# A change to a kernel

A Trainium2 kernel in raw Bass. Each change is traced through the code before it is run; then its result is given, and at the end why.

## The inputs

From the reference program:

~~~python
kernel_name = 'mk_conv_seq_d4_conv_nchw256_r2_b2a622'
~~~

The reference program's inputs, by name, type and shape:

~~~text
x: float32 [4, 128, 32, 32]
L0_conv_Wq: float32 [32, 128]
L0_conv_Wk: float32 [32, 128]
L0_conv_Wv: float32 [32, 128]
L0_conv_Wp: float32 [128, 32]
L1_conv_w1: float32 [32, 128]
L1_conv_bn1_g: float32 [32]
L1_conv_bn1_b: float32 [32]
L1_conv_bn1_m: float32 [32]
L1_conv_bn1_v: float32 [32]
L1_conv_woff: float32 [27, 32, 3, 3]
L1_conv_boff: float32 [27]
L1_conv_w2: float32 [32, 32, 3, 3]
L1_conv_dcn_b: float32 [32]
L1_conv_bn2_g: float32 [32]
L1_conv_bn2_b: float32 [32]
L1_conv_bn2_m: float32 [32]
L1_conv_bn2_v: float32 [32]
L1_conv_w3: float32 [128, 32]
L1_conv_bn3_g: float32 [128]
L1_conv_bn3_b: float32 [128]
L1_conv_bn3_m: float32 [128]
L1_conv_bn3_v: float32 [128]
L2_conv_wq: float32 [16, 128]
L2_conv_bq: float32 [16]
L2_conv_wk: float32 [16, 128]
L2_conv_bk: float32 [16]
L2_conv_wv: float32 [128, 128]
L2_conv_bv: float32 [128]
L2_conv_gamma: float32 [1, 128, 1, 1]
L3_conv_gn_w: float32 [128]
L3_conv_gn_b: float32 [128]
L3_conv_Wq: float32 [128, 128]
L3_conv_bq: float32 [128]
L3_conv_Wk: float32 [128, 128]
L3_conv_bk: float32 [128]
L3_conv_Wv: float32 [128, 128]
L3_conv_bv: float32 [128]
L3_conv_Wp: float32 [128, 128]
L3_conv_bp: float32 [128]
~~~

## The kernel

This version passes the check below. Parts that the changes do not touch are left out, as marked.

~~~python
import numpy as np
import concourse.bass as bass
from concourse import mybir
from contextlib import ExitStack
BATCH, C, H, W = 4, 128, 32, 32
N = H * W
P = 128
TILES = N // P
ROWS = P // W
HALF = 512
R = 32
QK2 = C // 8
TAPS = 9
CORNERS = 4
GROUP = C // 32
EPS = 1e-5
CELLS = H + 1
# ... lines 18 to 21 left out
OFFS = 3 * TAPS
# ... lines 23 to 42 left out
def build(nc, x_dram, weights_dram, out_dram):
# ... lines 44 to 48 left out
    with ctx:
        def sb(name, shape, dt=fp32):
            return ctx.enter_context(nc.sbuf_tensor(name, shape, dt))
        def sem(name):
            return ctx.enter_context(nc.semaphore(name))
        tables = [nc.dram_tensor(f"cell_table{n}", (TABLE, CORNERS * R), fp32).ap() for n in range(2)]
        wts = sb("wts", [P, WIDTH])
        def wt(name, rows=P):
            a, b = AT[name]
            return wts[0:rows, a:b]
# ... lines 59 to 70 left out
        inv = sb("inv", [P, TILES])
        oT = sb("oT", [P, TILES, C])
# ... lines 73 to 76 left out
        bn_s = sb("bn_s", [P, 3])
        bn_t = sb("bn_t", [P, 3])
        cells = sb("cells", [P, CELLS, CELLS])
        tabS = sb("tabS", [P, BATCH, TCHUNKS, P])
        x3s = y = cells[:, :, :].rearrange("p a b -> p (a b)")[:, 0:N]
        offs4 = h2_full = x2_sum = sb("offs4_h2_full_x2_sum", [P, N])
        probsT = sb("probsT", [P, N])
        at = 0
        coordinates = []
        for width in (OFFS, YX, YX, YX, YX, TAPS, TAPS):
            coordinates.append(probsT[:, at:at + TILES * width].rearrange("p (t k) -> p t k", k=width))
            at += TILES * width
        offs, yx, low, frac, rest, mask, mexp = coordinates
# ... lines 90 to 92 left out
        corner_w = sb("corner_w", [P, BATCH, TILES, TAPS * CORNERS])
        got = sb("got", [P, TILES, TAPS, CORNERS * R])
        weighed = sb("weighed", [P, TAPS, CORNERS * R])
# ... lines 96 to 107 left out
        v3T = sb("v3T", [P, TILES, C])
        u3 = sb("u3", [P, C])
        bvp3 = sb("bvp3", [P, C])
# ... lines 111 to 114 left out
        inv3 = sb("inv3", [P, TILES])
        probs = sb("probs", [P, 2, N])
        d4, inv0 = probs[:, 0, :], probs[:, 1, :]
        o3T = h3[:, :].rearrange("p (t c) -> p t c", c=C)
        def pb(name, width):
            return ctx.enter_context(nc.psum_tensor(name, [P, width], fp32))
        xs, xq, ys, yy = pb("xs", N), pb("xq", N), pb("ys", N), pb("yy", N)
        xo, xp = xq[:, 0:HALF], xq[:, HALF:N]
        yo, yt = yy[:, 0:HALF], yy[:, HALF:N]
# ... lines 124 to 130 left out
        x_ready, q_mm, q_high, q_ready, k_mm, k_high, k_ready, v_mm, v_ready = ({
            n: sem(f"{what}_{n}") for n in (0, 2)} for what in (
            "x_ready",
            "q_mm", "q_high", "q_ready",
            "k_mm", "k_high", "k_ready",
            "v_mm", "v_ready"))
        s_mm, max_done, shift_ready, shift_mm, shift_done, t_mm, exp_done, o_mm = ({
            n: sem(f"{what}_{n}") for n in (0, 2)} for what in (
            "s_mm", "max_done",
# ... lines 140 to 145 stand in the diff
        o4_copied = sem("o4_copied")
        d_mm = sem("d_mm")
        inv0_done = sem("inv0_done")
        inv0_mm = sem("inv0_mm")
        wp_mm = sem("wp_mm")
        x1_ready = sem("x1_ready")
        conv1_mm = sem("conv1_mm")
        cells_done = sem("cells_done")
# ... lines 154 to 159 left out
        corner_ready = sem("corner_ready")
        tab_mm = sem("tab_mm")
        tab_copied = sem("tab_copied")
# ... lines 163 to 193 left out
        inv3_done = sem("inv3_done")
# ... lines 195 to 197 left out
        o3_mm = sem("o3_mm")
        o3_norm = sem("o3_norm")
# ... lines 200 to 205 left out
        def quarter(c, n=1):
            return slice(c * R, (c + n) * R)
        @block.sync
        def _(sp):
# ... lines 210 to 213 left out
            with sp.Fori(0, BATCH // 2) as i:
                for n, table in enumerate(tables):
                    sp.wait_ge(tab_copied, 6 * i + 3 * n + 3)
# ... lines 217 to 233 left out
        def _(pool):
            rows_pair = rows_all[:, :, :].rearrange("p (a n) k -> p a n k", n=2)
            with pool.Fori(0, BATCH // 2) as i:
                for n, table in enumerate(tables):
# ... lines 238 to 242 left out
                    for t in range(TILES):
                        pool.wait_ge(slot_free, 2 * TILES * i + TILES * n + t + 1)
                        pool.sem_inc(pool_go, 1)
                        for k in range(TAPS):
                            at = t * TAPS + k
                            nc.gpsimd.indirect_dma_start(
                                got[:, t, k, :], None, table,
                                bass.IndirectOffsetOnAxis(ap=rows_cur[:, n, at:at + 1], axis=0)).then_inc(got_sem[t], 16)
        @block.tensor
        def _(pe):
# ... lines 253 to 280 left out
            def l0_values_in(i, h):
                for j in range(h * TILES // 2, (h + 1) * TILES // 2):
                    last = nc.tensor.matmul(xo[:, j * R:(j + 1) * R], xcur[:, j * P:(j + 1) * P], wt("wv0"),
# ... lines 284 to 286 left out
            def l0_scores(i, t):
                if t == 0:
                    pe.wait_ge(q_ready[0], i + 1)
# ... lines 290 to 292 left out
                scores(0, i, t, (xs, ys)[t % 2])
# ... lines 294 to 296 left out
            def l0_shifted(i, j):
# ... lines 298 to 302 left out
                shifted_scores(0, i, j, (ys, xs)[j % 2])
            def l0_parts(to, g, v):
                for bank, at in halves(to):
                    for c in range(4):
                        j = g * 4 + c
                        last = nc.tensor.matmul(bank[quarter(c), :], v(j), expT[:, j, at],
                                                start=g == 0, stop=g == TILES // 4 - 1)
                return last
            def l0_denominators(i):
                pe.wait_ge(exp_done[0], TILES * i + TILES - 1)
                l0_parts(ys, 0, lambda j: wt("ones0"))
                pe.wait_ge(exp_done[0], TILES * i + TILES)
                l0_parts(ys, 1, lambda j: wt("ones0")).then_inc(d4_mm, 1)
            def l0_values(i):
                l0_parts(xs, 0, lambda j: vT[:, j, C - R:C])
                l0_parts(xs, 1, lambda j: vT[:, j, C - R:C]).then_inc(o_mm[0], 1)
            def l0_end(i, samples_too):
                pe.wait_ge(d4_copied, i + 1)
                for t in range(TILES):
                    last = nc.tensor.matmul(ys[:, t:t + 1], d4[:, t * P:(t + 1) * P], wt("dsum"), start=True, stop=True)
                last.then_inc(d_mm, 1)
                if samples_too:
                    l1_turn(0, 3, xo)
# ... lines 326 to 328 left out
                for t in range(TILES):
                    last = nc.tensor.matmul(ys[:, t * P:(t + 1) * P], inv[:, t:t + 1].to_broadcast([P, P]), ident,
                                            start=True, stop=True)
                last.then_inc(inv0_mm, 1)
            def l1_conv1(i, h):
                nc.tensor.matmul((yt, yo)[h][:, :], wt("w1"),
                                 xall[:, bass.ds(i, 1), h * HALF:(h + 1) * HALF].rearrange("p b n -> p (b n)"),
                                 start=True, stop=True).then_inc(conv1_mm, 1)
            def l1_offsets(i, h):
                pe.wait_ge(cells_done, 2 * CORNERS * i + 2 * CORNERS)
                for n, (a, b) in enumerate(PLACES):
                    last = nc.tensor.matmul((yt, yo)[h][quarter(n), :], wt("woff")[:, quarter(n)],
# ... lines 341 to 355 stand in the diff
                        rows = P if k < TCHUNKS - 1 else TLAST
                        last = nc.tensor.transpose(bank[0:rows, (k - a) * P:(k - a + 1) * P],
                                                   flat[:, k * P:k * P + rows], ident)
                    last.then_inc(tab_mm, 1)
            def l1_turn(i, t, bank):
                pe.wait_ge(sample_ready, TILES * i + t + 1)
                if t:
                    pe.wait_ge(st_copied, TILES * i + t)
                for g in range(TURNS):
                    last = nc.tensor.transpose(bank[0:TR, g * P:(g + 1) * P], samples[:, t % 2, g * TR:(g + 1) * TR], ident)
                last.then_inc(st_mm, 1)
            def l1_conv2(i, h):
                pe.wait_ge(st_copied, TILES * i + (TILES // 2) * (h + 1))
                bank, at = halves(ys)[h]
                for g in range(TURNS):
                    last = nc.tensor.matmul(bank, wt("w2", TR)[:, g * P:(g + 1) * P], samplesT[:, g, at],
                                            start=g == 0, stop=g == TURNS - 1)
                if h:
                    last.then_inc(w2_mm, 1)
            def l1_conv3(i):
                pe.wait_ge(h2_split, i + 1)
                project(ys, w3_stack[:, :], h2_stack, w3_mm)
            def l2_q(i):
                pe.wait_ge(x_ready[2], i + 1)
                project(ys, wt("wq2"), x2, q_mm[2])
            def l2_k(i):
                project(xq, wt("wk2"), x2, k_mm[2])
            def l2_v(i):
                for j in range(TILES):
                    last = nc.tensor.matmul(xs[:, j * C:(j + 1) * C], x2[:, j * P:(j + 1) * P], wt("wv2"),
                                            start=True, stop=True)
                last.then_inc(v_mm[2], 1)
            def l2_scores(i, t):
                if t == 0:
                    pe.wait_ge(q_ready[2], i + 1)
# ... lines 391 to 399 left out
                shifted_scores(2, i, j, (xs, xq)[j % 2])
            def l2_values(i, t):
                if t == 0:
                    pe.wait_ge(exp_done[2], TILES * i + TILES)
                if t >= 2:
                    pe.wait_ge(o_norm, TILES * i + t - 1)
                weigh_values(2, t, (xo, xp)[t % 2][:, 0:C + 1], C)
            def l2_end(i):
                for t in range(TILES):
                    pe.wait_ge(o_norm, TILES * i + t + 1)
                    last = nc.tensor.transpose(xs[:, t * P:(t + 1) * P], oT[:, t, :], ident)
                last.then_inc(ot_mm, 1)
            def l3_groups(i):
                pe.wait_ge(mom_ready, i + 1)
                nc.tensor.matmul(yo[:, 0:2], wt("gavg"), mom[:, :], start=True, stop=True).then_inc(g_mm, 1)
# ... lines 415 to 417 left out
            def l3_k(i):
                project(ys, wt("wk3"), h3, k3_mm)
            def l3_values_in(i):
                pe.wait_ge(q3_ready, i + 1)
                for j in range(TILES):
                    last = nc.tensor.matmul(yy[:, j * C:(j + 1) * C], h3[:, j * P:(j + 1) * P], u3[:, :],
                                            start=True, stop=True)
                last.then_inc(v3_mm, 1)
            def l3_scores(i, t, pair):
                if t == 0:
                    pe.wait_ge(k3_ready, i + 1)
                for to, at in halves(pair):
                    last = nc.tensor.matmul(to, q3[:, t * P:(t + 1) * P], k3[:, at], start=True, stop=True)
                last.then_inc(s3_mm, 1)
            def l3_turn(i, t, h, bank):
                if h and bank is yt:
# ... lines 434 to 438 left out
                for j in range(TILES // 2):
                    at = (h * TILES // 2 + j) * P
                    last = nc.tensor.transpose(bank[:, j * P:(j + 1) * P], probs[:, t % 2, at:at + P], ident)
                last.then_inc(pt_mm, 1)
            def l3_values(i, t):
                pe.wait_ge(pt_act, TILES * i + t + 1)
                pe.wait_ge(pt_dve, TILES * i + t + 1)
                if t:
                    pe.wait_ge(o3_norm, TILES * i + t)
                for j in range(TILES):
                    last = nc.tensor.matmul(yo[:, 0:C], probsT[:, j * P:(j + 1) * P], v3T[:, j, :],
                                            start=j == 0, stop=j == TILES - 1)
                last.then_inc(o3_mm, 1)
            def l3_end(i):
                pe.wait_ge(o3_norm, TILES * i + TILES)
# ... lines 454 to 460 stand in the diff
                for t in range(TILES):
                    l0_scores(a, t)
                    if t in (3, 4):
                        l0_values_in(a, t - 3)
                    if b is not None and t in (1, 2):
                        l1_conv1(b, t - 1)
                    if b is not None and t == 6:
                        l1_offsets(b, 0)
                if b is not None:
                    l1_offsets(b, 1)
                l0_shift(a)
# ... lines 472 to 480 stand in the diff
                l0_denominators(a)
                if samples_too:
                    l1_turn(0, 1, xo)
                l0_values(a)
                if samples_too:
                    l1_turn(0, 2, xo)
                l0_end(a, samples_too)
                if b is not None:
                    pe.wait_ge(tab_copied, 3 * b + 3)
                if following is not None:
                    l0_project(following)
            def second_loop_step(a, b, c):
                L3, L2, SAMPLES = a is not None, b is not None, c is not None
                score_banks = (ys, ys) if L2 else (ys, xs)
                turn_banks = (yt, yt) if L2 else (yt, xp)
                if L2:
                    l2_q(b)
# ... lines 498 to 503 stand in the diff
                    l3_project(a)
                    if L2:
                        pe.wait_ge(q_ready[2], b + 1)
                    l3_k(a)
                    l3_values_in(a)
                if L2:
                    l2_scores(b, 0)
                if L3:
                    l3_scores(a, 0, ys)
                if L2:
# ... lines 514 to 519 stand in the diff
                        l3_turn(a, t, 0, turn_banks[0])
                    if L2 and t == 3:
                        shift_rows(2, b, xq)
                    if L3 and L2 and t + 1 < TILES:
                        l3_scores(a, t + 1, ys)
                    if L3 and not L2 and t + 2 < TILES:
                        l3_scores(a, t + 2, score_banks[t % 2])
                    if SAMPLES and t > 3:
                        if L3:
                            pe.wait_ge(o3_norm, TILES * a + t)
                        l1_turn(c, t - 4, yo)
                    if L3:
# ... lines 532 to 537 stand in the diff
                                l2_shifted(b, n - 6)
                            else:
                                l2_values(b, n - 14)
                    if SAMPLES and t > 3:
                        pe.wait_ge(st_copied, TILES * c + t - 3)
                    if L3:
                        l3_values(a, t)
                if SAMPLES:
                    l1_turn(c, 4, yt)
                    l1_turn(c, 5, yt)
                if L3:
                    l3_end(a)
                if L2:
                    for n in range(2, TILES):
                        l2_values(b, n)
                        if SAMPLES and n == 2:
                            l1_turn(c, 6, yt)
                            if L3:
                                pe.wait_ge(y_ready, a + 2)
                            l1_conv2(c, 0)
                        if SAMPLES and n == 3:
                            l1_turn(c, 7, yt)
                        if SAMPLES and n == 4:
                            l1_conv2(c, 1)
                        if SAMPLES and n == 6:
# ... lines 563 to 565 left out
            l0_project(0)
            first_loop_step(0, None, 1)
            pe.wait_ge(weights_in, 16)
# ... lines 569 to 592 stand in the diff
            second_loop_step(BATCH - 2, BATCH - 1, None)
            second_loop_step(BATCH - 1, None, None)
        @block.scalar
        def _(act):
            def copy(to, bank):
                return nc.scalar.activation(to, bank, ACT.Copy)
# ... lines 599 to 601 left out
            def shift_copy(L, i, bank):
                act.wait_ge(shift_mm[L], i + 1)
                copy(q_stack[quarter(3), :], bank[quarter(3), :]).then_inc(shift_done[L], 1)
            def l0_project(i):
                act.wait_ge(q_mm[0], i + 1)
                nc.scalar.activation(q_stack[0:3 * R, :], xq[0:3 * R, :], ACT.Copy, scale=float(R) ** -0.5)\
# ... lines 608 to 610 left out
            def l0_values_in(i):
                act.wait_ge(v_mm[0], i + 1)
                copy(vT[:, :, C - R:C], xo[:, 0:TILES * R].rearrange("p (j r) -> p j r", r=R)).then_inc(v_ready[0], 1)
            def l0_end(i):
                act.wait_ge(o_mm[0], i + 1)
# ... lines 616 to 630 stand in the diff
                                     bias=wt("boff")).then_inc(off4_copied, 1)
# ... lines 632 to 639 stand in the diff
                    copy(to, bank[0:rows, 0:(b - a) * P].rearrange("p (k d) -> p k d", d=P)).then_inc(tab_copied, 1)
            def l1_turn(i, t, bank):
                act.wait_ge(st_mm, TILES * i + t + 1)
                copy(samplesT[:, :, t * P:(t + 1) * P],
                     bank[0:TR, 0:TURNS * P].rearrange("p (g n) -> p g n", g=TURNS)).then_inc(st_copied, 1)
            def l1_conv2(i):
                act.wait_ge(w2_mm, i + 1)
                for to in (h2_full, h2_stack):
                    nc.scalar.activation(to[:, :], ys[:, :], ACT.Relu, bias=bn_t[:, 1:2], scale=bn_s[:, 1:2])\
                        .then_inc(h2_high, 1)
            def l1_end(i):
                act.wait_ge(x2_added, i + 1)
                nc.scalar.activation(x2[:, :], x2_sum[:, :], ACT.Relu, bias=bn_t[:, 2:3]).then_inc(x_ready[2], 1)
            def l1_keep(i):
                copy(xall[:, bass.ds(i, 1), :].rearrange("p b n -> p (b n)"), x2[:, :]).then_inc(x2_copied, 1)
            def l2_q(i):
                act.wait_ge(q_mm[2], i + 1)
                nc.scalar.activation(q_stack[0:3 * R, :], ys[0:3 * R, :], ACT.Identity, bias=wt("bq2")[0:3 * R, :])\
                    .then_inc(q_high[2], 1)
            def l2_k(i):
# ... lines 660 to 665 stand in the diff
            def l3_norm(i):
                act.wait_ge(gaff_ready, i + 1)
                nc.scalar.activation(h3[:, :], x3[:, :], ACT.Identity, bias=gbias[:, :], scale=gscale[:, :])\
                    .then_inc(h3_ready, 1)
            def l3_residual(i):
                act.wait_ge(y_out, 16 * i + 16)
                nc.scalar.activation(x3s[:, :], x3[:, :], ACT.Identity, bias=bp3s[:, :], scale=2.0 ** -0.5)\
                    .then_inc(h3_ready, 1)
            def l3_q(i):
                act.wait_ge(q3_mm, i + 1)
                nc.scalar.activation(q3[:, :], yy[:, :], ACT.Identity, bias=bq3s[:, :], scale=float(C) ** -0.5)\
                    .then_inc(q3_ready, 1)
            def l3_k(i):
                act.wait_ge(k3_mm, i + 1)
                nc.scalar.activation(k3[:, :], ys[:, :], ACT.Identity, bias=wt("bk3")).then_inc(k3_ready, 1)
            def l3_exp(i, t, pair):
                act.wait_ge(max3_done, TILES * i + t + 1)
                if t >= 2:
                    act.wait_ge(pt_mm, 2 * TILES * i + 2 * (t - 1))
                nc.scalar.activation(probs[:, t % 2, :], pair[:, :], ACT.Exp, bias=neg_max3[:, t:t + 1],
                                     accum_out=denom3[:, t:t + 1]).then_inc(exp3_done, 1)
# ... lines 687 to 695 stand in the diff
                shift_copy(0, a, xs)
                if b is not None:
                    l1_offsets(b, 1)
                for j in range(TILES):
                    exponentials(0, a, j, (ys, xs)[j % 2])
# ... lines 701 to 707 stand in the diff
                if following is not None:
                    l0_next(following)
                l0_end(a)
                if samples_too:
                    l1_turn(0, 2, xo)
                    l1_turn(0, 3, xo)
                if following is not None:
                    l0_project(following)
            def second_loop_step(a, b, c):
# ... lines 717 to 722 stand in the diff
                    l2_k(b)
                if L3:
# ... lines 725 to 727 left out
                if L2:
                    l1_keep(b)
                if L3:
# ... lines 731 to 736 stand in the diff
                        l1_turn(c, t - 4, yo)
                    if L3:
                        l3_turn(a, t, yt if L2 else xp)
                    if L2 and 3 <= t < 7:
                        exponentials(2, b, 2 * t - 6, xs)
                    if L3 and t + 1 < TILES:
# ... lines 743 to 752 stand in the diff
            act.wait_ge(weights0_in, 16)
            l0_project(0)
# ... lines 755 to 759 left out
            for b in range(2, BATCH):
                act.wait_ge(x_in[b], 16)
# ... lines 762 to 780 stand in the diff
                second_loop_step(i, i + 1, i + 2)
            second_loop_step(BATCH - 2, BATCH - 1, None)
            second_loop_step(BATCH - 1, None, None)
        @block.vector
        def _(dve):
            def low_part(stack, c, bank, n, before, high, done, op=ALU.add):
                dve.wait_ge(high, n)
                nc.vector.scalar_tensor_tensor(stack[quarter(c), :], bank[quarter(c), :], before,
                                               stack[quarter(c), :].bitcast(fp32), op, ALU.subtract).then_inc(done, 1)
# ... lines 790 to 793 left out
            def shift_parts(L, i):
                dve.drain()
                nc.vector.tensor_copy(shift[:, :, 0:1], neg_max[:, :].rearrange("p (t a) -> p t a", a=1))
                dve.drain()
                nc.vector.tensor_tensor(shift[:, :, 1:2], neg_max[:, :].rearrange("p (t a) -> p t a", a=1),
                                        shift[:, :, 0:1], ALU.subtract).then_inc(shift_ready[L], 1)
            def l0_project(i):
                low_part(q_stack, 2, xq, i + 1, float(R) ** -0.5, q_high[0], q_ready[0], ALU.mult)
                low_part(k_stack, 1, yy, i + 1, 0.0, k_high[0], k_ready[0])
            def l0_denominators(i, samples_too):
                dve.wait_ge(d4_mm, i + 1)
                nc.vector.tensor_copy(d4, ys[:, :]).then_inc(d4_copied, 1)
                if samples_too:
                    l1_samples(0, 3)
                dve.wait_ge(d_mm, i + 1)
                nc.vector.reciprocal(inv[:, :], ys[:, 0:TILES]).then_inc(inv0_done, 1)
                if samples_too:
                    l1_samples(0, 4)
            def l0_end(i):
                dve.wait_ge(inv0_mm, i + 1)
                nc.vector.tensor_copy(inv0, ys[:, :])
                dve.drain()
                dve.wait_ge(wp_mm, i + 1)
                nc.vector.tensor_tensor(inv0, xs[:, :], inv0, ALU.mult)
# ... lines 818 to 826 stand in the diff
                                        wt("base").rearrange("p (t k) -> p t k", k=YX), ALU.add)
                dve.drain()
                nc.vector.tensor_scalar(yx[:, :, :], yx[:, :, :], -1.0, float(H), ALU.max, ALU.min)
                dve.drain()
                nc.vector.tensor_scalar(low[:, :, :], yx[:, :, :], 0.5, ROUND, ALU.add, ALU.add)
                dve.drain()
                nc.vector.tensor_scalar(low[:, :, :], low[:, :, :], ROUND, None, ALU.subtract)
                dve.drain()
                nc.vector.scalar_tensor_tensor(rows_all[:, bass.ds(i, 1), :].rearrange("p b (t k) -> p (b t) k", k=TAPS),
                                               low[:, :, 0:TAPS], float(CELLS), low[:, :, TAPS:YX],
                                               ALU.mult, ALU.add).then_inc(rows_ready, 1)
                nc.vector.scalar_tensor_tensor(frac[:, :, :], yx[:, :, :], 1.0, low[:, :, :], ALU.add, ALU.subtract)
                dve.drain()
                nc.vector.tensor_scalar(rest[:, :, :], frac[:, :, :], -1.0, 1.0, ALU.mult, ALU.add)
                dve.wait_ge(mask_exp, i + 1)
                nc.vector.tensor_scalar(mask[:, :, :], mexp[:, :, :], 1.0, None, ALU.add)
                dve.drain()
                nc.vector.reciprocal(mask[:, :, :], mask[:, :, :])
                dve.drain()
                for dy, part in enumerate((rest, frac)):
                    nc.vector.tensor_tensor(wy[:, dy, :, :], part[:, :, 0:TAPS], mask[:, :, :], ALU.mult)
                dve.drain()
                for c in range(CORNERS):
                    part = (rest, frac)[c % 2]
                    to = corner_w[:, bass.ds(i, 1), :, :].rearrange("p b t (k c) -> p (b t k) c", c=CORNERS)[:, :, c]
                    last = nc.vector.tensor_tensor(to.rearrange("p (t k) -> p t k", k=TAPS), wy[:, c // 2, :, :],
                                                   part[:, :, TAPS:YX], ALU.mult)
                last.then_inc(corner_ready, 1)
            def l1_weigh(i, t):
                dve.wait_ge(got_sem[t], 16 * TAPS * (i + 1))
                w = corner_w[:, bass.ds(i, 1), t, :].rearrange("p b k -> p (b k)")
                nc.vector.tensor_tensor(weighed[:, :, :].rearrange("p k (c r) -> p (k c) r", r=R),
                                        got[:, t, :, :].rearrange("p k (c r) -> p (k c) r", r=R),
                                        w.rearrange("p (k a) -> p k a", a=1).to_broadcast([P, TAPS * CORNERS, R]),
                                        ALU.mult).then_inc(slot_free, 1)
                dve.drain()
                if t == TILES - 1:
                    dve.sem_inc(table_free, 1)
            def l1_add(i, t):
# ... lines 866 to 870 left out
                dve.drain()
            def l1_samples(i, t):
                l1_weigh(i, t)
                l1_add(i, t)
            def l1_conv2(i):
                dve.wait_ge(h2_high, 2 * i + 2)
                nc.vector.tensor_tensor(h2_stack[quarter(2, 2), :], h2_full[quarter(2, 2), :],
                                        h2_stack[quarter(2, 2), :].bitcast(fp32), ALU.subtract).then_inc(h2_split, 1)
            def l1_end(i):
                dve.wait_ge(w3_mm, i + 1)
                nc.vector.scalar_tensor_tensor(x2_sum[:, :], ys[:, :], bn_s[:, 2:3],
                                               xall[:, bass.ds(i, 1), :].rearrange("p b n -> p (b n)"),
                                               ALU.mult, ALU.add).then_inc(x2_added, 1)
            def l2_v(i):
                dve.wait_ge(v_mm[2], i + 1)
                nc.vector.tensor_tensor(vT[:, :, 0:C], xs[:, :].rearrange("p (j c) -> p j c", c=C),
                                        wt("bv2").rearrange("p (a c) -> p a c", a=1).to_broadcast([P, TILES, C]),
                                        ALU.add).then_inc(v_ready[2], 1)
# ... lines 889 to 897 stand in the diff
                nc.vector.scalar_tensor_tensor(x3[:, :], xs[:, :], wt("gamma"),
                                               xall[:, bass.ds(i, 1), :].rearrange("p b n -> p (b n)"), ALU.mult,
                                               ALU.add).then_inc(x3_ready, 1)
            def l3_moments(i):
                dve.drain()
                for h in range(2):
                    nc.vector.bn_stats(stats[:, h, :], x3[:, h * HALF:(h + 1) * HALF])
                dve.drain()
                nc.vector.bn_aggr(mom[:, :], stats[:, :, :].rearrange("p h s -> p (h s)"))
                dve.drain()
                nc.vector.scalar_tensor_tensor(mom[:, 1:2], mom[:, 0:1], mom[:, 0:1], mom[:, 1:2], ALU.mult,
                                               ALU.add).then_inc(mom_ready, 1)
            def l3_norm(i):
                dve.wait_ge(g_mm, i + 1)
                nc.vector.tensor_copy(gmom[:, :], yo[:, 0:2])
                dve.drain()
                nc.vector.tensor_scalar(gsq[:, :], gmom[:, 0:1], gmom[:, 0:1], EPS, ALU.mult, ALU.subtract)
                dve.drain()
                nc.vector.tensor_tensor(gvar[:, :], gmom[:, 1:2], gsq[:, :], ALU.subtract).then_inc(gvar_ready, 1)
                dve.wait_ge(gstd_ready, i + 1)
                nc.vector.reciprocal(gscale[:, :], gstd[:, :])
                dve.drain()
                nc.vector.tensor_tensor(gscale[:, :], gscale[:, :], wt("gn_w"), ALU.mult)
                dve.drain()
                nc.vector.tensor_tensor(gbias[:, :], gmom[:, 0:1], gscale[:, :], ALU.mult)
                dve.drain()
                nc.vector.tensor_tensor(gbias[:, :], wt("gn_b"), gbias[:, :], ALU.subtract).then_inc(gaff_ready, 1)
            def l3_values_in(i):
                dve.wait_ge(v3_mm, i + 1)
                nc.vector.tensor_tensor(v3T[:, :, :], yy[:, :].rearrange("p (j c) -> p j c", c=C),
                                        bvp3[:, :].rearrange("p (a c) -> p a c", a=1).to_broadcast([P, TILES, C]),
# ... lines 929 to 933 left out
            def l3_turn(i, t):
                dve.wait_ge(pt_mm, 2 * TILES * i + 2 * t + 1)
                nc.vector.tensor_copy(probsT[:, 0:HALF], yt[:, :]).then_inc(pt_dve, 1)
# ... lines 937 to 946 stand in the diff
                nc.vector.scalar_tensor_tensor(y[:, :], ys[:, :], 2.0 ** -0.5, x3s[:, :], ALU.mult,
                                               ALU.add).then_inc(y_ready, 1)
            def first_loop_step(a, b, following, samples_too=False):
                for t in range(TILES):
# ... lines 951 to 957 stand in the diff
                l0_denominators(a, samples_too)
                l0_end(a)
                if following is not None:
                    l0_project(following)
            def second_loop_step(a, b, c):
                L3, L2, SAMPLES = a is not None, b is not None, c is not None
                if L3:
                    l3_moments(a)
                    l3_norm(a)
                if L2:
                    low_part(q_stack, 2, ys, b + 1, wt("bq2")[quarter(2), :], q_high[2], q_ready[2])
                    low_part(k_stack, 1, xq, b + 1, wt("bk2")[quarter(1), :], k_high[2], k_ready[2])
                    l2_v(b)
                if L3:
                    l3_values_in(a)
                if L2:
                    maximum(2, b, 0, xq)
                if L3:
                    l3_max(a, 0, ys)
                if L2:
                    maximum(2, b, 1, xs)
                for t in range(TILES):
                    if L3:
                        l3_turn(a, t)
                    if SAMPLES and t >= 3:
                        l1_weigh(c, t - 3)
                    if L3:
# ... lines 985 to 1004 stand in the diff
                    if SAMPLES:
                        l1_samples(c, 6)
                    for n in range(2, TILES):
                        l2_values(b, n)
                        if SAMPLES and n == 2:
                            l1_samples(c, 7)
                        if SAMPLES and n == 4:
                            l1_conv2(c)
                        if SAMPLES and n == 6:
                            l1_end(c)
                    l2_end(b)
            nc.vector.memset(cells[:, :, :], 0.0)
            nc.vector.memset(shift[:, :, :], 0.0)
            nc.vector.memset(vT[:, :, C:C + 1], 1.0)
# ... lines 1019 to 1024 left out
            nc.vector.tensor_copy(k_stack[quarter(3), :], wt("ones")[quarter(3), :].to_broadcast([R, N]))
# ... lines 1026 to 1032 left out
            nc.vector.tensor_scalar(bq3s[:, :], wt("bq3"), float(C) ** -0.5, None, ALU.mult)
            nc.vector.tensor_scalar(bp3s[:, :], wt("bp3"), 2.0 ** -0.5, None, ALU.mult)
            dve.drain()
            for c in (1, 3):
                nc.vector.tensor_tensor(w3_stack[quarter(c), :], wt("w3")[quarter(c), :],
                                        w3_stack[quarter(c), :].bitcast(fp32), ALU.subtract)
            dve.wait_ge(setup_sqrt, 1)
            nc.vector.reciprocal(bn_s[:, :], bn_std[:, :])
            dve.drain()
            nc.vector.tensor_tensor(bn_s[:, :], bn_s[:, :], wt("bn_g"), ALU.mult)
            dve.drain()
            nc.vector.tensor_tensor(bn_t[:, :], wt("bn_m"), bn_s[:, :], ALU.mult)
            dve.drain()
            nc.vector.tensor_tensor(bn_t[:, :], wt("bn_b"), bn_t[:, :], ALU.subtract)
            dve.drain()
            nc.vector.scalar_tensor_tensor(bn_t[:, 1:2], bn_s[:, 1:2], wt("dcn_b"), bn_t[:, 1:2], ALU.mult,
# ... lines 1049 to 1051 left out
            with dve.Fori(0, BATCH - 2) as i:
                first_loop_step(i + 1, i, i + 2)
            dve.wait_ge(corner_ready, 1)
# ... lines 1055 to 1062 stand in the diff
            with dve.Fori(0, BATCH - 2) as i:
                second_loop_step(i, i + 1, i + 2)
            second_loop_step(BATCH - 2, BATCH - 1, None)
            second_loop_step(BATCH - 1, None, None)
def pack(a):
# ... lines 1068 to 1084 left out
    for n, (name, k) in enumerate((("bn_g", "g"), ("bn_b", "b"), ("bn_m", "m"), ("bn_v", "v"))):
# ... lines 1086 to 1088 left out
    order = [2 * k for k in range(TAPS)] + [2 * k + 1 for k in range(TAPS)] + list(range(YX, OFFS))
    woff = a["L1_conv_woff"][order]
    to = np.zeros((CORNERS, R, 4, R), np.float32)
    for n, (oy, ox) in enumerate(PLACES):
        for c in range(CORNERS):
            ky, kx = oy + c // 2, ox + c % 2
            if (oy == 0 or ky == 2) and (ox == 0 or kx == 2):
                to[c, :, n, :OFFS] = woff[:, :, ky, kx].T
    put("woff", to.reshape(P, -1))
    put("boff", column(a["L1_conv_boff"][order]))
    put("osum", np.concatenate([np.eye(R, OFFS)] * 4, axis=0))
    p, t, k = np.arange(P)[:, None, None], np.arange(TILES)[None, :, None], np.arange(TAPS)[None, None, :]
    by, bx = t * ROWS + p // W - 1 + k // 3, p % W - 1 + k % 3 + 0 * t
# ... lines 1102 to 1111 left out
    put("bv2", np.broadcast_to(a["L2_conv_bv"], (P, C)))
# ... lines 1113 to 1119 left out
    put("bv3", np.broadcast_to(column(a["L3_conv_bv"]), (C, P)))
# ... lines 1121 to 1137 left out
~~~

## The check

Each version is built for the chip and then run in the instruction-level simulator with its race detector on. The run must end, and the outputs must be finite and agree with the reference within bounds. A version can fail by a data race, a semaphore race, a deadlock, NaN or inf, wrong values, a read of memory that it has not written, or a refusal by the build. The simulator fills memory that was never written with NaN and refuses most reads of bytes that still belong to an earlier tile. The race detector takes semaphore waits and drains, with what follows from them, as order. Queue order serves between TensorE's matmuls and transposes, except in the row-tile case below; on another engine it does not order a compute instruction's write after an earlier compute instruction's read, whatever the distance. It also counts as data races, when nothing orders them, two engines on one PSUM bank and 32-partition quadrant, reads included; two matmuls from different row tiles of one tiling mode into one bank and quadrant; and two Pool instructions in which different Q7 cores both read or both write the same 16 partitions, the cores being counted from each operand's start partition. A wait on an engine's compute instruction covers its earlier compute instructions. Most reads of SBUF or PSUM bytes last written under another tensor's name are refused, padding included.

## Change 1, to the kernel above

~~~diff
--- before.py
+++ after.py
@@ -140,6 +140,7 @@
             "shift_ready", "shift_mm", "shift_done",
             "t_mm", "exp_done",
             "o_mm"))
+        inv2_done = sem("inv2_done")
         o_norm = sem("o_norm")
         ot_mm = sem("ot_mm")
         d4_mm, d4_copied = sem("d4_mm"), sem("d4_copied")
@@ -341,15 +342,15 @@
                                             cells[:, h * H // 2 + a:(h + 1) * H // 2 + a, b:b + W],
                                             start=True, stop=True)
                 last.then_inc(off4_mm, 1)
-            def l1_offsets_turn(i):
+            def l1_offsets_turn(i, bank):
                 pe.wait_ge(off4_copied, 2 * i + 2)
                 for t in range(TILES):
-                    last = nc.tensor.matmul(xp[:, t * OFFS:(t + 1) * OFFS], offs4[:, t * P:(t + 1) * P], wt("osum"),
+                    last = nc.tensor.matmul(bank[:, t * OFFS:(t + 1) * OFFS], offs4[:, t * P:(t + 1) * P], wt("osum"),
                                             start=True, stop=True)
                 last.then_inc(off_mm, 1)
-            def l1_table(i):
+            def l1_table(i, third):
                 flat = cells[:, :, :].rearrange("p a b -> p (a b)")
-                for n, (bank, a, b) in enumerate(TABLE_BANKS):
+                for n, (bank, a, b) in enumerate(((yt, 0, 4), (yo, 4, 8), (third, 8, 9))):
                     if n == 2:
                         pe.wait_ge(off_read, i + 1)
                     for k in range(a, b):
@@ -454,7 +455,6 @@
                 for t in range(TILES):
                     last = nc.tensor.transpose(ys[:, t * P:(t + 1) * P], o3T[:, t, :], ident)
                 last.then_inc(ot3_mm, 1)
-            TABLE_BANKS = ((yt, 0, 4), (yo, 4, 8), (xp, 8, 9))
             def first_loop_step(a, b, following, samples_too=False):
                 if b is not None:
                     pe.wait_ge(x1_ready, b + 1)
@@ -472,9 +472,9 @@
                 for j in range(TILES):
                     l0_shifted(a, j)
                     if b is not None and j == 1:
-                        l1_offsets_turn(b)
+                        l1_offsets_turn(b, xp)
                     if b is not None and j == 4:
-                        l1_table(b)
+                        l1_table(b, xp)
                 pe.wait_ge(v_ready[0], a + 1)
                 if samples_too:
                     l1_turn(0, 0, xo)
@@ -498,6 +498,9 @@
                     l2_k(b)
                 if L3:
                     l3_groups(a)
+                if L2 and not L3:
+                    pe.wait_ge(q_ready[2], b + 1)
+                    l1_offsets_turn(BATCH - 1, ys)
                 if L2:
                     l2_v(b)
                 if L3:
@@ -514,6 +517,8 @@
                     pe.wait_ge(v_ready[2], b + 1)
                     l2_scores(b, 1)
                 for t in range(TILES):
+                    if L2 and not L3 and t == 3:
+                        pe.wait_ge(tab_copied, 3 * BATCH)
                     if L3:
                         if not L2 and t == 0:
                             l3_scores(a, 1, xs)
@@ -532,6 +537,8 @@
                         l3_turn(a, t, 1, turn_banks[1])
                     if L2:
                         for n in (2 * t, 2 * t + 1):
+                            if not L3 and n == 4:
+                                l1_table(BATCH - 1, ys)
                             if t < 3:
                                 l2_scores(b, n + 2)
                             elif t < 7:
@@ -569,24 +576,21 @@
             with pe.Fori(0, BATCH - 2) as i:
                 first_loop_step(i + 1, i, i + 2)
             first_loop_step(BATCH - 1, BATCH - 2, None, samples_too=True)
+            l1_turn(0, 4, xo)
             pe.wait_ge(x1_ready, BATCH)
+            l1_conv1(BATCH - 1, 0)
             nc.tensor.matmul(ys[:, 0:C], wt("wvT3"), wt("wp3"), start=True, stop=True)
             nc.tensor.matmul(ys[:, C:2 * C], wt("bv3"), wt("wp3"), start=True, stop=True).then_inc(setup_pe, 1)
-            for h in range(2):
-                l1_conv1(BATCH - 1, h)
-            l1_turn(0, 4, xo)
             l1_turn(0, 5, xo)
-            for h in range(2):
-                l1_offsets(BATCH - 1, h)
+            l1_conv1(BATCH - 1, 1)
             l1_turn(0, 6, xo)
             pe.wait_ge(setup_act, 2)
             l1_conv2(0, 0)
             l1_turn(0, 7, xo)
-            l1_offsets_turn(BATCH - 1)
             l1_conv2(0, 1)
-            l1_table(BATCH - 1)
+            for h in range(2):
+                l1_offsets(BATCH - 1, h)
             l1_conv3(0)
-            pe.wait_ge(tab_copied, 3 * BATCH)
             second_loop_step(None, 0, 1)
             with pe.Fori(0, BATCH - 2) as i:
                 second_loop_step(i, i + 1, i + 2)
@@ -616,15 +620,14 @@
                 copy(o4, xs[:, :]).then_inc(o4_copied, 1)
             def l0_next(i):
                 copy(xcur[:, :], xall[:, bass.ds(i, 1), :].rearrange("p b n -> p (b n)")).then_inc(x_ready[0], 1)
-            def l1_cells(i):
-                for h, bank in enumerate((yt, yo)):
-                    act.wait_ge(conv1_mm, 2 * i + h + 1)
-                    for c in range(CORNERS):
-                        dy, dx = c // 2, c % 2
-                        at = slice(1 - dy + h * H // 2, 1 - dy + (h + 1) * H // 2)
-                        nc.scalar.activation(cells[quarter(c), at, 1 - dx:1 - dx + W],
-                                             bank[quarter(c), :].rearrange("p (a b) -> p a b", b=W), ACT.Relu,
-                                             bias=bn_t[quarter(c), 0:1], scale=bn_s[quarter(c), 0:1]).then_inc(cells_done, 1)
+            def l1_cells(i, h):
+                act.wait_ge(conv1_mm, 2 * i + h + 1)
+                for c in range(CORNERS):
+                    dy, dx = c // 2, c % 2
+                    at = slice(1 - dy + h * H // 2, 1 - dy + (h + 1) * H // 2)
+                    nc.scalar.activation(cells[quarter(c), at, 1 - dx:1 - dx + W],
+                                         (yt, yo)[h][quarter(c), :].rearrange("p (a b) -> p a b", b=W), ACT.Relu,
+                                         bias=bn_t[quarter(c), 0:1], scale=bn_s[quarter(c), 0:1]).then_inc(cells_done, 1)
             def l1_offsets(i, h):
                 act.wait_ge(off4_mm, 2 * i + h + 1)
                 nc.scalar.activation(offs4[:, h * HALF:(h + 1) * HALF], (yt, yo)[h][:, :], ACT.Identity,
@@ -632,8 +635,8 @@
             def l1_mask(i):
                 act.wait_ge(off_read, i + 1)
                 nc.scalar.activation(mexp[:, :, :], offs[:, :, YX:OFFS], ACT.Exp, scale=-1.0).then_inc(mask_exp, 1)
-            def l1_table(i):
-                for n, (bank, a, b) in enumerate(((yt, 0, 4), (yo, 4, 8), (xp, 8, 9))):
+            def l1_table(i, third):
+                for n, (bank, a, b) in enumerate(((yt, 0, 4), (yo, 4, 8), (third, 8, 9))):
                     rows = P if n < 2 else TLAST
                     act.wait_ge(tab_mm, 3 * i + n + 1)
                     to = tabS[0:rows, bass.ds(i, 1), a:b, :].rearrange("p i k d -> p (i k) d")
@@ -660,6 +663,10 @@
                 act.wait_ge(k_mm[2], i + 1)
                 nc.scalar.activation(k_stack[0:3 * R, :], xq[0:3 * R, :], ACT.Identity, bias=wt("bk2")[0:3 * R, :])\
                     .then_inc(k_high[2], 1)
+            def l2_values(i, t):
+                act.wait_ge(inv2_done, TILES * i + t + 1)
+                nc.scalar.activation(oT[:, t, :], (xo, xp)[t % 2][:, 0:C], ACT.Copy, scale=inv[:, t:t + 1])\
+                    .then_inc(o_norm, 1)
             def l3_deviation(i):
                 act.wait_ge(gvar_ready, i + 1)
                 nc.scalar.activation(gstd[:, :], gvar[:, :], ACT.Sqrt).then_inc(gstd_ready, 1)
@@ -687,9 +694,14 @@
             def l3_turn(i, t, bank):
                 act.wait_ge(pt_mm, 2 * TILES * i + 2 * t + 2)
                 copy(probsT[:, HALF:N], bank[:, :]).then_inc(pt_act, 1)
+            def l3_values(i, t):
+                act.wait_ge(o3_mm, TILES * i + t + 1)
+                act.wait_ge(inv3_done, TILES * i + t + 1)
+                nc.scalar.activation(o3T[:, t, :], yo[:, 0:C], ACT.Copy, scale=inv3[:, t:t + 1]).then_inc(o3_norm, 1)
             def first_loop_step(a, b, following, samples_too=False):
                 if b is not None:
-                    l1_cells(b)
+                    for h in range(2):
+                        l1_cells(b, h)
                 l0_values_in(a)
                 if b is not None:
                     l1_offsets(b, 0)
@@ -701,7 +713,7 @@
                     if b is not None and j == 3:
                         l1_mask(b)
                     if b is not None and j == 5:
-                        l1_table(b)
+                        l1_table(b, xp)
                 if samples_too:
                     l1_turn(0, 0, xo)
                     l1_turn(0, 1, xo)
@@ -717,6 +729,9 @@
                 L3, L2, SAMPLES = a is not None, b is not None, c is not None
                 if L2:
                     l2_q(b)
+                if L2 and not L3:
+                    for h in range(2):
+                        l1_offsets(BATCH - 1, h)
                 if L3:
                     l3_deviation(a)
                 if L2:
@@ -731,6 +746,12 @@
                     l3_residual(a)
                     l3_exp(a, 0, ys)
                 for t in range(TILES):
+                    if L3 and t:
+                        l3_values(a, t - 1)
+                    if L2 and not L3 and t == 1:
+                        l1_mask(BATCH - 1)
+                    if L2 and not L3 and t == 2:
+                        l1_table(BATCH - 1, ys)
                     if L2 and t == 3:
                         shift_copy(2, b, xq)
                     if SAMPLES and t > 3:
@@ -743,10 +764,23 @@
                         l3_exp(a, t + 1, (ys if L2 else (ys, xs)[(t + 1) % 2]))
                     if L2 and 3 <= t < 7:
                         exponentials(2, b, 2 * t - 5, xq)
+                if L2:
+                    l2_values(b, 0)
+                    l2_values(b, 1)
+                if L3:
+                    l3_values(a, TILES - 1)
                 if SAMPLES:
-                    for t in range(4, TILES):
-                        l1_turn(c, t, yt)
-                    l1_conv2(c)
+                    l1_turn(c, 4, yt)
+                    l1_turn(c, 5, yt)
+                if L2:
+                    for n in range(2, TILES):
+                        if n < TILES - 1:
+                            l2_values(b, n)
+                        if SAMPLES and n in (2, 3):
+                            l1_turn(c, n + 4, yt)
+                        if SAMPLES and n == 4:
+                            l1_conv2(c)
+                if SAMPLES:
                     l1_end(c)
             act.dma_start(xall[:, 0, :], x_view[0]).then_inc(x_in[0], 16)
             act.dma_start(wts[:, FIRST:WIDTH], weights_dram[:, FIRST:WIDTH]).then_inc(weights_in, 16)
@@ -762,19 +796,16 @@
             with act.Fori(0, BATCH - 2) as i:
                 first_loop_step(i + 1, i, i + 2)
             first_loop_step(BATCH - 1, BATCH - 2, None, samples_too=True)
+            l1_turn(0, 4, xo)
+            l1_cells(BATCH - 1, 0)
             act.wait_ge(setup_pe, 1)
             for n, to in enumerate((u3, bvp3)):
                 copy(to[:, :], ys[:, n * C:(n + 1) * C]).then_inc(setup_act, 1)
-            l1_cells(BATCH - 1)
-            l1_turn(0, 4, xo)
             l1_turn(0, 5, xo)
-            for h in range(2):
-                l1_offsets(BATCH - 1, h)
             l1_turn(0, 6, xo)
+            l1_cells(BATCH - 1, 1)
             l1_turn(0, 7, xo)
-            l1_mask(BATCH - 1)
             l1_conv2(0)
-            l1_table(BATCH - 1)
             l1_end(0)
             second_loop_step(None, 0, 1)
             with act.Fori(0, BATCH - 2) as i:
@@ -818,9 +849,9 @@
                 dve.drain()
                 x = xall[:, bass.ds(i, 1), :].rearrange("p b n -> p (b n)")
                 nc.vector.tensor_tensor(x, inv0, x, ALU.add).then_inc(x1_ready, 1)
-            def l1_coordinates(i):
+            def l1_coordinates(i, bank):
                 dve.wait_ge(off_mm, i + 1)
-                nc.vector.tensor_copy(offs[:, :, :], xp[:, 0:TILES * OFFS].rearrange("p (t k) -> p t k", k=OFFS))\
+                nc.vector.tensor_copy(offs[:, :, :], bank[:, 0:TILES * OFFS].rearrange("p (t k) -> p t k", k=OFFS))\
                     .then_inc(off_read, 1)
                 dve.drain()
                 nc.vector.tensor_tensor(yx[:, :, :], offs[:, :, 0:YX],
@@ -889,9 +920,11 @@
             def l2_values(i, t):
                 dve.wait_ge(o_mm[2], TILES * i + t + 1)
                 bank = (xo, xp)[t % 2]
-                nc.vector.reciprocal(inv[:, t:t + 1], bank[:, C:C + 1])
-                dve.drain()
-                nc.vector.tensor_scalar(oT[:, t, :], bank[:, 0:C], inv[:, t:t + 1], None, ALU.mult).then_inc(o_norm, 1)
+                nc.vector.reciprocal(inv[:, t:t + 1], bank[:, C:C + 1]).then_inc(inv2_done, 1)
+                if t == TILES - 1:
+                    dve.drain()
+                    nc.vector.tensor_scalar(oT[:, t, :], bank[:, 0:C], inv[:, t:t + 1], None, ALU.mult)\
+                        .then_inc(o_norm, 1)
             def l2_end(i):
                 dve.wait_ge(ot_mm, i + 1)
                 dve.wait_ge(x2_copied, i + 1)
@@ -937,10 +970,6 @@
             def l3_inverse(i, t):
                 dve.wait_ge(exp3_done, TILES * i + t + 1)
                 nc.vector.reciprocal(inv3[:, t:t + 1], denom3[:, t:t + 1]).then_inc(inv3_done, 1)
-            def l3_values(i, t):
-                dve.wait_ge(o3_mm, TILES * i + t + 1)
-                dve.wait_ge(inv3_done, TILES * i + t + 1)
-                nc.vector.tensor_scalar(o3T[:, t, :], yo[:, 0:C], inv3[:, t:t + 1], None, ALU.mult).then_inc(o3_norm, 1)
             def l3_end(i):
                 dve.wait_ge(ot3_mm, i + 1)
                 dve.wait_ge(h3_ready, 2 * i + 2)
@@ -951,7 +980,7 @@
                     maximum(0, a, t, (xs, ys)[t % 2])
                 shift_parts(0, a)
                 if b is not None:
-                    l1_coordinates(b)
+                    l1_coordinates(b, xp)
                 if samples_too:
                     for t in range(3):
                         l1_samples(0, t)
@@ -985,20 +1014,20 @@
                         if t + 1 < TILES:
                             l3_max(a, t + 1, (ys if L2 else (ys, xs)[(t + 1) % 2]))
                         l3_inverse(a, t)
+                    if L2 and not L3 and t == 0:
+                        l1_coordinates(BATCH - 1, ys)
                     if L2 and t < 3:
                         maximum(2, b, 2 * t + 2, xq)
                         maximum(2, b, 2 * t + 3, xs)
                     if SAMPLES and t >= 3:
                         l1_add(c, t - 3)
-                    if L3:
-                        l3_values(a, t)
                     if L2 and t == 2:
                         shift_parts(2, b)
-                    if SAMPLES and t == 7:
-                        l1_samples(c, 5)
-                if L2:
-                    l2_values(b, 0)
-                    l2_values(b, 1)
+                    if L2 and t == 7:
+                        l2_values(b, 0)
+                        l2_values(b, 1)
+                if SAMPLES:
+                    l1_samples(c, 5)
                 if L3:
                     l3_end(a)
                 if L2:
@@ -1055,8 +1084,6 @@
             first_loop_step(BATCH - 1, BATCH - 2, None, samples_too=True)
             for t in range(5, TILES):
                 l1_samples(0, t)
-            l1_coordinates(BATCH - 1)
-            dve.wait_ge(corner_ready, BATCH)
             l1_conv2(0)
             l1_end(0)
             second_loop_step(None, 0, 1)
~~~

### Trace

1. Hunks in order.
   - Semaphore `inv2_done` is new.
   - PE `l1_offsets_turn` and `l1_table` take a bank; `TABLE_BANKS` goes; the first loop passes `xp`.
   - The PE second-loop step with L2 and not L3 gains `l1_offsets_turn(BATCH - 1, ys)`, `l1_table(BATCH - 1, ys)` and a `tab_copied` wait.
   - The PE middle part is reordered (`conv1` halves, turns, offsets).
   - ACT `l1_cells` is split by half. ACT gains `l2_values` (reads `xo`/`xp` and `inv`, writes `oT`, increments `o_norm`) and `l3_values` (reads `yo` and `inv3`, writes `o3T`, increments `o3_norm`).
   - The ACT step order changes, and offsets, mask and table of batch 3 move into the first second-loop step.
   - DVE `l1_coordinates` takes a bank. DVE `l2_values` keeps the reciprocal (increments `inv2_done`) and multiplies only at t = 7. DVE `l3_values` goes. `l1_coordinates(3, ys)` moves, and `dve.wait_ge(corner_ready, BATCH)` goes.

2. PE middle part. `l1_conv1(3, 0)` writes `yt` after `x1_ready` 4. The batch 2 table that used `yt`, `yo` and `xp` is closed by `pe.wait_ge(tab_copied, 3 * b + 3)`, which is 9. ACT `l1_cells(3, 0)` waits for `conv1_mm` 7 and `(3, 1)` for 8. `l1_offsets(3, h)` waits for `cells_done` 8*3+8 = 32, which is both halves, so ACT has finished with `yt` and `yo` before they are overwritten. ACT issues `l1_cells(3, 1)` before turn 7 and needs only turn 6 first, so no cycle forms. The `setup_pe` results in `ys` are read before `setup_act` 2, which precedes `l1_conv2(0, 0)`.

3. `offs4` shares bytes with `h2_full` and `x2_sum`. Could ACT overwrite `x2_sum` for batch 3 while `l1_end(0)` still reads it? ACT `l1_end(0)` increments `x_ready[2]`, PE `l2_q` waits for it and increments `q_mm[2]`, and ACT `l2_q` waits for that before `l1_offsets(3, 0)`. The chain holds. Later ACT `l1_conv2(1)` writes `h2_full`; PE's reads of `offs4` precede `off_mm` 4, then `off_read` 4, for which ACT `l1_mask(3)` waits.

4. Bank `ys` in step (None, 0, 1). `l2_q` writes it; ACT's read precedes `q_high` and DVE's precedes `q_ready[2]`. PE has `pe.wait_ge(q_ready[2], b + 1)` before the offsets turn, which writes 8*27 = 216 columns. DVE copies them out and gives `off_read` 4. The third table part waits for `off_read` 4 before writing `ys`. ACT reads it before `tab_copied` 12, for which PE waits at t = 3, before `l1_turn(c, 0, yo)` at t = 4 and before `l1_conv2(c, 0)` into `ys`. No overlap.

5. Cycle check there. DVE at t = 0 waits for `off_mm` 4 (issued by PE before the scores), then `mask_exp` 4. ACT reaches `l1_mask(3)` at t = 1 with only `off_read` needed. PE reaches the table at n = 4, and ACT waits for `tab_mm` 10 to 12 at its t = 2. Each wait looks to an earlier event. SP asks for `tab_copied` 12 only at i = 1, n = 1, which is batch 3.

6. Coordinates live in `probsT`, 8*117 = 936 columns of 1024. L3 is absent in this step, so `l3_turn` does not touch it. The allocation of `wy` and the contents of the Pool lines before the gathers are left out, so nothing is concluded on them. The removed `corner_ready` wait: `corner_w` of batch 3 is first read in step (1, 2, 3), and `dve.drain()` in `shift_parts` and each `l1_weigh` comes between.

7. ACT `l3_values`. Operands are PSUM `yo`, SBUF `inv3` as scale and SBUF `o3T`, all fp32 and legal. It waits for `o3_mm` and `inv3_done`. PE's next write of `yo` waits for `o3_norm` 8a+t, all of whose increments come from ACT. `inv3` of the next batch is rewritten after DVE `l3_end` has waited for `ot3_mm`, which follows all eight `o3_norm` increments. Closed.

8. ACT `l2_values`, t = 0, batch i. DVE writes `inv[:, 0:1]` and gives `inv2_done` 8i+1; ACT reads `xo` only afterwards. PE `l2_values` at t = 2 waits for `o_norm` 8i+1 before reusing `xo`. At t = 3 it waits for 8i+2, a second ACT increment. The middle trip t = 5 waits for 8i+4, ACT's t = 3. These increments all come from one engine in order.

9. End of that batch. Does `o_norm` still name one producer per value? ACT has `if n < TILES - 1: l2_values(b, n)`, so it increments for t = 0 to 6. DVE has `if t == TILES - 1:` with `.then_inc(o_norm, 1)`, so it increments for t = 7. PE `l2_values` at t = 7 waits for `o_norm` 8i+6, satisfied by ACT's t = 0 to 5. It then raises `o_mm[2]` to 8i+8. DVE's t = 7 path waits only for that, does the reciprocal, drains its own queue and multiplies. Nothing in it waits for ACT's t = 6 activation.

10. Can other work order the two? With SAMPLES, DVE runs `l1_end(c)` at n = 6, which waits for `w3_mm`. That depends on `h2_split` and so on ACT `l1_conv2` at n = 4, before ACT's t = 6. In step (2, 3, None) even that is absent. The wait for `inv2_done` orders DVE's t = 6 reciprocal before ACT's t = 6 read, not ACT's t = 6 before DVE's t = 7. The two increments are unordered.

11. Consumer: PE `l2_end` does `pe.wait_ge(o_norm, TILES * i + t + 1)` and then `nc.tensor.transpose(..., oT[:, t, :], ident)`. For batch 0, t = 6, the wait is for 7. Six ACT increments plus either ACT's t = 6 or DVE's t = 7 can satisfy it. If DVE's comes first, PE transposes `oT[:, 6, :]` while ACT may still be writing it. The wait for 8 needs both, but comes after that transpose is issued. The Trainium skill's overview says that engines run in parallel and synchronize only through semaphores, so neither engine's queue supplies the missing order.

12. Weighing. The moved batch 3 work closes on its waits, as do `l3_values` and the banks. The fault left is `o_norm` 8i+7, a wait two engines' increments can meet, present from the first second-loop step. The `oT` overlap is its data consequence and needs the adverse timing, while the ambiguous increment exists on every schedule. The forecast is a semaphore race report, with a data race on `oT[:, 6, :]` as the nearer alternative.

Verdict before the run: it fails with a semaphore race (chance of passing: 7 in 100).

### Result

The version failed with a semaphore race.

~~~text
SemaphoreRace: DVE (I-3683) increments semaphore 145:o_norm from 7 to 8 and is not ordered after PE (I-1468)'s wait for it >= 7, which can be met by Activation (I-2844) (incremented it to 7) and also by this update: on hardware the wait may pass after either.
~~~

## Trying a fix

Steps 9 to 11 found this: in the first batch, DVE's `t == 7` increment takes `o_norm` from 7 to 8 in the message and is unordered against Activation's seventh increment, which PE's wait for 7 counts. DVE must wait for that seventh increment before giving its own.

~~~diff
--- before.py
+++ after.py
@@ -923,4 +923,5 @@
                 nc.vector.reciprocal(inv[:, t:t + 1], bank[:, C:C + 1]).then_inc(inv2_done, 1)
                 if t == TILES - 1:
+                    dve.wait_ge(o_norm, TILES * i + TILES - 1)
                     dve.drain()
                     nc.vector.tensor_scalar(oT[:, t, :], bank[:, 0:C], inv[:, t:t + 1], None, ALU.mult)\
~~~

DVE's eighth increment now follows all seven Activation increments counted by PE's wait, in every batch. Activation's t = 6 needs only `inv2_done` 8i+7, which DVE gives before `l1_end` and the new wait, so the printed code shows no cycle. The next batch's increments follow PE's transposes through `o_mm[2]`. The moved batch 3 work closes on its waits, but left-out aliases such as `wy` could still hide a second fault. Chance of passing: 82 in 100.

The patched version passed the check.

The pass bears out the forecast: no cycle and no second fault showed in the simulator; the patched version was not run on a chip. The patch cures the fault, since `o_norm` 8i+7 can now come only from ACT. It gives up the overlap of DVE's last drain and multiply with ACT's t = 6 activation. The forecast's remark on `wy` was a guess at left-out lines.

## Why change 1 failed

Where every increment of the semaphore adds 1, as on `o_norm`, a wait for at least a count names a producer only if every increment that it does not count is ordered after the wait, or after the increments that it counts. The message's "is not ordered after" and "can be met by" apply that rule.

Before the change DVE made all eight `o_norm` increments of a batch, one per tile and in order, so each count named its own tile.

A chip could be harmed. Engines synchronize only through semaphores (the Trainium skill's architecture overview), so PE could transpose `oT[:, 6, :]` before ACT has written it. That timing was not run.

The trace in hindsight. The forecast of the trace was right, and steps 9 to 11 decided it.

Step 9's "It then raises `o_mm[2]` to 8i+8" rests on the body of `weigh_values`, which is left out. Step 6 left open `wy` and the Pool lines before the gathers. The patched version keeps that moved work and passes, which settles those doubts for the check only.

The data race on `oT[:, 6, :]`, named in step 12 as a consequence, is closed in the patched version by the same wait: PE passes 8i+7 only after ACT's t = 6 activation has completed.

To carry over. When a change moves some iterations of a loop to another engine while both keep incrementing one semaphore, list for each wait value every set of increments that can reach it, the last iterations included. Unless each increment that a wait does not count is already ordered after that wait or after the increments that it counts, add such an order: for example, make the later producer wait for the earlier one's count before it increments, or give each producer its own semaphore and recount the per-batch thresholds.
